# A change to a kernel

A Trainium2 kernel in raw Bass. Each change is traced through the code before it is run; then its result is given, and at the end why.

## The inputs

From the reference program:

~~~python
kernel_name = 'mk_adj_ffn_d2_adj_r2_2b304d'
~~~

The reference program's inputs, by name, type and shape:

~~~text
x: float32 [8192, 128]
adj: int32 [8192, 8192]
L0_gnn_W: float32 [128, 128]
L0_gnn_a: float32 [256, 1]
L0_ffn_W_gat: float32 [128, 16]
L0_ffn_att_src: float32 [4, 4]
L0_ffn_att_dst: float32 [4, 4]
L0_ffn_b_gat: float32 [16]
L0_ffn_ln_gamma: float32 [16]
L0_ffn_ln_beta: float32 [16]
L0_ffn_W1: float32 [4, 128, 256]
L0_ffn_b1: float32 [4, 256]
L0_ffn_W2: float32 [4, 256, 128]
L0_ffn_b2: float32 [4, 128]
L0_ffn_edge_index: int32 [2, 524288]
L1_gnn_W1: float32 [128, 128]
L1_gnn_b1: float32 [128]
L1_gnn_W2: float32 [128, 128]
L1_gnn_Ww: float32 [1, 128]
L1_gnn_bw: float32 [1]
L1_ffn_router_w: float32 [8, 128]
L1_ffn_w1: float32 [8, 341, 128]
L1_ffn_w2: float32 [8, 128, 341]
L1_ffn_w3: float32 [8, 341, 128]
~~~

## The kernel

This version passes the check below. Parts that the changes do not touch are left out, as marked.

~~~python
import math
from contextlib import ExitStack
import concourse.bass as bass
from concourse import mybir
ALU = mybir.AluOpType
ACT = mybir.ActivationFunctionType
AX = mybir.AxisListType
F32 = mybir.dt.float32
BF16 = mybir.dt.bfloat16
I32 = mybir.dt.int32
U16 = mybir.dt.uint16
U8 = mybir.dt.uint8
FP8 = mybir.dt.float8e4
P = 128
BANK = 512
EPS = 1e-5
# ... lines 17 to 23 left out
class Chain:
    def __init__(self, eng, sem):
        self.eng, self.sem, self.n = eng, sem, 0
    def __call__(self, ins):
        self.n += 1
        ins.then_inc(self.sem, 1)
        self.eng.wait_ge(self.sem, self.n)
class Phase:
# ... lines 32 to 41 left out
    def sbuf(self, name, shape, dtype=F32):
        return self.stack.enter_context(self.nc.sbuf_tensor(f"{self.tag}_{name}", shape, dtype))
    def psum(self, name, shape, dtype=F32):
        return self.stack.enter_context(self.nc.psum_tensor(f"{self.tag}_{name}", shape, dtype))
    def sem(self, name):
        sem = self.nc.alloc_semaphore(f"{self.tag}_{name}")
        self.taken.append(sem.num)
# ... lines 49 to 55 stand in the diff
    step(nc.vector.tensor_scalar(mean, mean, 1.0 / width, None, ALU.mult))
    step(nc.vector.tensor_tensor(Y[:], X[:], mean.unsqueeze(2).to_broadcast([P, T, width]), ALU.subtract))
    step(nc.vector.tensor_tensor(work, Y[:], Y[:], ALU.mult))
    step(nc.vector.tensor_reduce(var, work, AX.X, ALU.add))
    step(nc.vector.tensor_scalar(var, var, 1.0 / width, EPS, ALU.mult, ALU.add))
    nc.vector.tensor_copy(rstd, var).then_inc(rsqrt_ready, 1)
# ... lines 62 to 67 stand in the diff
        with nc.Block() as block:
            @block.gpsimd
            def _(pool):
# ... lines 71 to 75 left out
def project_l0(nc, ident, x, W, a, H, WD, work, srow, scol, dcol, low, levels):
    N, D = x.shape
    T = N // P
    G = T // 4
    with Phase(nc, "pj0") as ph:
        X = ph.sbuf("X", [P, T, D])
        XT = ph.sbuf("XT", [P, T, D])
        Wt = ph.sbuf("W", [P, D])
        WT = ph.sbuf("WT", [P, D])
# ... lines 85 to 91 stand in the diff
        ones = ph.sbuf("ones", [2, P])
# ... lines 93 to 100 stand in the diff
        with nc.Block() as block:
            @block.sync
            def _(sp):
                sp.dma_start(Wt[:], W).then_inc(w_in, 16)
                sp.dma_start(Wlast[:], W[D - 1:D, :].to_broadcast([P, D])).then_inc(last_in, 16)
                for s in range(2):
# ... lines 107 to 113 stand in the diff
                dve.wait_ge(last_in, 16)
# ... lines 115 to 130 stand in the diff
                step(nc.vector.tensor_copy(scol[:], both[:, :, 0]))
                dve.sem_inc(scol_ok, 1)
                step(nc.vector.tensor_copy(dcol[:], both[:, :, 1]))
# ... lines 134 to 145 left out
                step(nc.vector.tensor_scalar(lev[:], lev[:], 1.0, 1.0 / REACH, ALU.add, ALU.mult))
                step(nc.vector.tensor_scalar(lev[:], lev[:], 1.0, float(MOST_LEVELS), ALU.add, ALU.min))
                step(nc.vector.tensor_copy(levels[:], lev[:]))
# ... lines 149 to 155 stand in the diff
                act.dma_start(srow[0:N, :].rearrange("(t p) o -> t (p o)", p=P), srows[:]).then_inc(s_out, 16)
                act.dma_start(srow[N:, :].rearrange("(t p) o -> t (p o)", p=P), srows[0:4, :]).then_inc(s_out, 16)
                act.wait_ge(s_out, 32)
            @block.tensor
            def _(pe):
                pe.wait_ge(w_in, 48)
# ... lines 162 to 179 stand in the diff
                nc.tensor.transpose(PS[0:2, 7, 0:P], ext[:], ident[:]).then_inc(ext_turned, 1)
                pe.wait_ge(diag_ok, 1)
                nc.tensor.matmul(PS[:, 7, P:P + 2], ones[:], diag[:], start=True, stop=True).then_inc(all_ok, 1)
def project_edges(nc, ident, x, X, W_gat, att_src, att_dst, XT, tab):
    N, D = x.shape
    T = N // P
    G = T // 4
    HE = W_gat.shape[1]
    NH, NE = att_src.shape
    with Phase(nc, "pj1") as ph:
        Y = ph.sbuf("Y", [P, T, D])
        E = ph.sbuf("E", [P, T, D])
        Wg = ph.sbuf("Wg", [P, HE])
# ... lines 193 to 199 stand in the diff
        xt_ok, xt_out, h_ok, tab_ok, tab_out = ph.sems("xt_ok", "xt_out", "h_ok", "tab_ok", "tab_out")
        with nc.Block() as block:
            @block.sync
            def _(sp):
                sp.dma_start(Y[:], x.rearrange("(t p) d -> p t d", p=P)).then_inc(x_in, 16)
                sp.dma_start(Wg[:], W_gat).then_inc(w_in, 16)
                for k, v in enumerate((att_src, att_dst)):
                    sp.dma_start(att[:, k, :], v.rearrange("(o h) e -> o (h e)", o=1).to_broadcast([P, HE])).then_inc(w_in, 16)
# ... lines 208 to 211 left out
            def _(dve):
                step = Chain(dve, dve_step)
                nc.vector.tensor_scalar(E[:], X[:], 0.0, None, ALU.min).then_inc(neg_ok, 1)
                dve.wait_ge(x_in, 16)
# ... lines 216 to 227 stand in the diff
                dve.wait_ge(w_in, 48)
                for k in range(2):
                    step(nc.vector.tensor_tensor(prod[:], hrow.rearrange("p (t c) -> p t c", t=T),
                                                 att[:, k, :].unsqueeze(1).to_broadcast([P, T, HE]), ALU.mult))
                    step(nc.vector.tensor_reduce(rows[:, :, HE + k * NH:HE + (k + 1) * NH],
                                                 prod[:].rearrange("p t (h e) -> p t h e", h=NH), AX.X, ALU.add))
                dve.sem_inc(tab_ok, 1)
            @block.scalar
            def _(act):
# ... lines 237 to 261 stand in the diff
                        ins = nc.tensor.transpose(PS[:, g % 2, k * P:(k + 1) * P], Y[:, 4 * g + k, :], ident[:])
                    ins.then_inc(xt_ok, 1)
                    if g:
                        turned(g - 1)
                        project(g - 1)
                turned(G - 1)
                project(G - 1).then_inc(h_ok, 1)
def split_rows(nc, step, pos, rows_per, inv_rows, neg_rows, gap, q_int, rest, flip, q_out, idx_out):
    step(nc.vector.tensor_scalar(q_int, pos, inv_rows, None, ALU.mult))
    step(nc.vector.scalar_tensor_tensor(out=rest, in0=q_int, scalar=neg_rows, in1=pos, op0=ALU.mult, op1=ALU.add))
    step(nc.vector.scalar_tensor_tensor(out=flip, in0=rest, scalar=0.0, in1=q_int, op0=ALU.is_lt, op1=ALU.subtract))
    step(nc.vector.scalar_tensor_tensor(out=q_out, in0=rest, scalar=rows_per, in1=flip, op0=ALU.is_ge, op1=ALU.subtract))
    return nc.vector.scalar_tensor_tensor(out=idx_out, in0=q_out, scalar=gap, in1=pos, op0=ALU.mult, op1=ALU.add)
def sort_edges(nc, ident, edge_index, N, rec, plan, self_idx, self_rec, ctl, endi, cont, repeat, runs):
    E = edge_index.shape[1]
    CE = E // P
# ... lines 278 to 285 left out
    with Phase(nc, "sort") as ph:
# ... lines 287 to 293 left out
        before = ph.sbuf("before", [P, P])
# ... lines 295 to 300 left out
        with Phase(nc, "pack") as pk:
# ... lines 302 to 312 left out
            e_in, made, z_ok, step_p, dve_step, cnt_ok, tot_ok, fill_ok, fill_out = pk.sems(
# ... lines 314 to 457 left out
        with Phase(nc, "count") as pc:
# ... lines 459 to 469 left out
            hot, counted, hist_ok, tot_ok, base_ok, dve_step, zero_ok = pc.sems(
                "hot", "counted", "hist_ok", "tot_ok", "base_ok", "dve_step", "zero_ok")
            same_hot, same_counted, same_ok = pc.sems("same_hot", "same_counted", "same_ok")
            runs_clear, runs_out = pc.sems("runs_clear", "runs_out")
            clear = pc.sbuf("clear", [P, CHUNK, runs.shape[1]])
            HC = CE // 2
            with nc.Block() as block:
# ... lines 477 to 480 left out
                def _(sp):
                    rows = runs.rearrange("(p t) c -> p t c", p=P)
                    sp.wait_ge(runs_clear, 1)
                    with sp.Fori(0, LMAX // CHUNK) as i:
                        sp.dma_start(rows[:, bass.ds(i * CHUNK, CHUNK), :], clear[:]).then_inc(runs_out, 16)
# ... lines 486 to 542 left out
        with Phase(nc, "place") as pp:
# ... lines 544 to 560 left out
            hot, ttd, optd, ddd, hcopy, hupd, looked, placed, dve_step, id_ok = pp.sems(
# ... lines 562 to 668 left out
        pool.indirect_dma_start(rec, bass.IndirectOffsetOnAxis(ap=self_idx[:, f:f + 1], axis=0),
                                self_rec[:, f, :], None).then_inc(scat[f], 16)
# ... lines 671 to 701 left out
    T = score.shape[1]
# ... lines 703 to 714 left out
def gate_nodes(nc, ident, rec, tab, runs, ctl, endi, cont, repeat, b_gat, ln_gamma, ln_beta, gates, XT, W1, b1, W2, b2, y, YB, y_in):
    N, TW = tab.shape
    NE = gates.shape[1]
    HE = b_gat.shape[0]
    NH = HE // NE
    NF = N // P
    S = NH + HE
# ... lines 722 to 728 left out
    D, HID = W1.shape[1], W1.shape[2]
# ... lines 730 to 736 left out
    with Phase(nc, "gat") as ph:
# ... lines 738 to 740 left out
        after = ph.sbuf("after", [P, 2], I32)
        with Phase(nc, "runs") as pr:
# ... lines 743 to 758 left out
            first_in, after_in, after_ok, firsti_ok, rc_read, dve_step, ex_ok, exp_ok, run_ok, packed = pr.sems(
# ... lines 760 to 777 left out
            w_in, b2_clear, b2_in, b2_ok, h_ok, hid_ok, y_ok, y_used = pr.sems(
# ... lines 779 to 782 left out
            with nc.Block() as block:
# ... lines 784 to 823 left out
                def _(dve):
# ... lines 825 to 857 left out
                    with dve.Fori(0, pairs) as i:
                        step = LoopSteps(dve, dve_step, START + i * (2 * STEPS))
                        now = step.now
                        for b in range(2):
# ... lines 862 to 885 left out
                            dve.wait_ge(exp_ok, k + 1)
# ... lines 887 to 896 left out
                def _(act):
# ... lines 898 to 903 left out
                    def decays(k):
# ... lines 905 to 907 left out
                        nc.scalar.activation(decay[:, NH:S, 1:C1].rearrange("p (h e) c -> p h e c", h=NH),
                                             ex[:, 1].unsqueeze(2).to_broadcast([P, NH, NE, CK]), ACT.Exp).then_inc(exp_ok, 1)
                    def pack(i, b, k):
                        act.wait_ge(run_ok, k + 3)
                        act.wait_ge(rn_out[b], i * 16 + 16)
                        nc.scalar.copy(RN[b][:], RW[b][:, :, 1:C1].rearrange("p w c -> p c w")).then_inc(packed, 1)
                        act.wait_ge(packed, k + 3)
                        act.sem_inc(passed, 1)
                        act.dma_start(nv[:, bass.ds(k * CK, CK), :], RN[b][:]).then_inc(rn_out[b], 16)
                    def hidden(g, e):
                        for k in range(K):
                            act.wait_ge(h_ok, g * (NE * K) + e * K + k + 1)
                            nc.scalar.activation(HH[e % 2][k][:], HP[:, e % 2 * K + k, :], ACT.Gelu, bias=b1col[:, e, k:k + 1]).then_inc(hid_ok, 1)
                    def leave(g, e):
                        u, x = g * NE + e, (e - 1) % NE
                        act.wait_ge(y_ok, u + 1)
                        act.wait_ge(y_out[x], g * 16 + 16)
                        nc.scalar.copy(YS[x][:], YP[:, x % 2, :]).then_inc(y_used, 1)
# ... lines 926 to 928 left out
                    act.wait_ge(w_in, 16 * (1 + K + NE * K))
# ... lines 930 to 947 left out
                def _(pe):
                    def hidden(g, e):
                        for k in range(K):
# ... lines 951 to 953 left out
                            nc.tensor.matmul(HP[:, e % 2 * K + k, :], up[:, e, k * P:(k + 1) * P], XT[:, bass.ds(g * GQ, GQ), :],
                                             start=True, stop=True).then_inc(h_ok, 1)
                    def output(g, e):
# ... lines 957 to 965 left out
                        ins.then_inc(y_ok, 1)
                    pe.wait_ge(b2_ok, 1)
                    pe.sem_inc(y_ok, 1)
                    pe.wait_ge(w_in, 16 * (1 + K + NE * K))
# ... lines 970 to 980 left out
        with Phase(nc, "carry") as pc:
# ... lines 982 to 997 left out
            dve_step, ends_ok, turned_ok, ex_ok, exp_ok, handed_ok, back_ok, spread_ok, placed, run_in, counted = pc.sems(
                "dve_step", "ends_ok", "turned_ok", "ex_ok", "exp_ok", "handed_ok", "back_ok", "spread_ok", "placed", "run_in", "counted")
            with nc.Block() as block:
                @block.vector
                def _(dve):
# ... lines 1003 to 1028 left out
                    dve.wait_ge(exp_ok, 1)
# ... lines 1030 to 1036 left out
                def _(act):
                    act.wait_ge(ex_ok, 1)
                    nc.scalar.activation(ex[:], ex[:], ACT.Exp).then_inc(exp_ok, 1)
# ... lines 1040 to 1060 left out
                def _(pool):
                    nc.gpsimd.iota(count[:], pattern=[[1, P]], base=0, channel_multiplier=0,
                                   allow_small_or_imprecise_dtypes=True).then_inc(counted, 1)
                    for f in range(NF):
                        pool.indirect_dma_start(RE[:, f, :], None, runs, bass.IndirectOffsetOnAxis(ap=endi[:, f:f + 1], axis=0)).then_inc(run_in, 16)
                    pool.wait_ge(run_in, 16 * NF)
        with Phase(nc, "node") as pn:
# ... lines 1068 to 1075 left out
            agg = pn.sbuf("agg", [P, NF, HE])
            tmp = pn.sbuf("tmp", [P, NF, HE])
            small = pn.sbuf("small", [P, 3, NF])
# ... lines 1079 to 1084 left out
            same_in = pn.sem("same_in")
            par_in, dve_step, ex_ok, exp_ok, var_ok, sqrt_ok, top_ok, top_exp, gates_ok, gates_out = pn.sems(
                "par_in", "dve_step", "ex_ok", "exp_ok", "var_ok", "sqrt_ok", "top_ok", "top_exp", "gates_ok", "gates_out")
            with nc.Block() as block:
                @block.sync
                def _(sp):
                    for k, v in enumerate((b_gat, ln_gamma, ln_beta)):
                        sp.dma_start(par[:, k, :], v.rearrange("(o c) -> o c", o=1).to_broadcast([P, HE])).then_inc(par_in, 16)
                    sp.dma_start(lastrow[:], tab[N - 1:N, :].to_broadcast([P, TW])).then_inc(same_in, 16)
                    sp.dma_start(owna[:], tab.rearrange("(p f) c -> p f c", p=P)[:, :, HE + NH:TW]).then_inc(same_in, 16)
# ... lines 1095 to 1098 left out
                def _(dve):
# ... lines 1100 to 1104 left out
                    def row(k):
# ... lines 1106 to 1110 left out
                    step(nc.vector.tensor_tensor(owna[:], owna[:], lastrow[:, HE:HE + NH].unsqueeze(1).to_broadcast([P, NF, NH]), ALU.add))
# ... lines 1112 to 1115 left out
                    step(nc.vector.tensor_tensor(ex[:, 2], vl[:], mm[:], ALU.subtract))
                    step(nc.vector.tensor_tensor(ex[:, 0], RE[:, :, 0:NH], mm[:], ALU.subtract))
                    step(nc.vector.tensor_tensor(ex[:, 1], cm[:], mm[:], ALU.subtract))
                    dve.sem_inc(ex_ok, 1)
                    dve.wait_ge(exp_ok, 1)
# ... lines 1121 to 1126 left out
                    step(nc.vector.reciprocal(sm[:], sm[:]))
                    step(nc.vector.tensor_tensor(heads(agg[:]), heads(RE[:, :, 2 * NH:W]), over(ex[:, 0]), ALU.mult))
                    step(nc.vector.tensor_tensor(heads(tmp[:]), CE[:, S + NH:2 * S, :].rearrange("p (h e) f -> p f h e", h=NH), over(ex[:, 1]), ALU.mult))
                    step(nc.vector.tensor_tensor(agg[:], agg[:], tmp[:], ALU.add))
                    step(nc.vector.tensor_tensor(heads(tmp[:]), over(vl[:]), heads(lastrow[:, 0:HE].unsqueeze(1).to_broadcast([P, NF, HE])), ALU.mult))
                    step(nc.vector.tensor_tensor(agg[:], agg[:], tmp[:], ALU.add))
# ... lines 1133 to 1139 stand in the diff
                    step(nc.vector.tensor_scalar(sc[:], sc[:], 1.0 / NH, None, ALU.mult))
                    top_two(nc, step, sc[:], left[:], [sel[0][:], sel[1][:]], best, free[:])
                    nc.vector.tensor_tensor(g2[:, 1, :], best[:, 1, :], best[:, 0, :], ALU.subtract).then_inc(top_ok, 1)
                    dve.wait_ge(top_exp, 1)
                    step(nc.vector.tensor_scalar(g2[:, 0, :], g2[:, 1, :], 1.0, None, ALU.add))
                    step(nc.vector.reciprocal(g2[:, 0, :], g2[:, 0, :]))
# ... lines 1146 to 1150 left out
                def _(act):
                    act.wait_ge(ex_ok, 1)
                    nc.scalar.activation(ex[:], ex[:], ACT.Exp).then_inc(exp_ok, 1)
                    act.wait_ge(var_ok, 1)
                    nc.scalar.activation(small[:, 1, :], small[:, 2, :], ACT.Sqrt).then_inc(sqrt_ok, 1)
# ... lines 1156 to 1158 left out
class LoopSteps:
    def __init__(self, eng, sem, base=0):
        self.eng, self.sem, self.base, self.n = eng, sem, base, 0
    def __call__(self, ins):
        self.n += 1
        ins.then_inc(self.sem, 1)
        return self.base + self.n
    def now(self, ins):
        self.eng.wait_ge(self.sem, self(ins))
def attend_leaky(nc, adj, adjT, H, WD, srow, scol, dcol, low, levels, prop, ident, beside):
    D = prop.shape[2]
    T = prop.shape[1] - 4
    N = T * P
    D1 = D + 1
    RT = 4
    R = RT * P
# ... lines 1175 to 1192 left out
    with Phase(nc, "at0") as ph:
# ... lines 1194 to 1206 left out
        todo = ph.sbuf("todo", [P, T + RT])
        agg = ph.sbuf("agg", [P, R])
        res = ph.sbuf("res", [P, RT, D1])
        st = ph.sbuf("st", [P, 3, RT])
        mean = ph.sbuf("mean", [P, D])
# ... lines 1212 to 1216 left out
        start_ok, sum_ok, sum_out, mean_ok, mean_out, dve_step, passed = ph.sems(
            "start_ok", "sum_ok", "sum_out", "mean_ok", "mean_out", "dve_step", "passed")
        turned, relud, made, mult, agg_out, projected, res_out, ev_ok, exp_ok, q_ok, q_out = ph.sems(
            "turned", "relud", "made", "mult", "agg_out", "projected", "res_out", "ev_ok", "exp_ok", "q_ok", "q_out")
        h_ok, low_ok, s_in = ph.sems("h_ok", "low_ok", "s_in")
        copied = [ph.sem("copied_act"), ph.sem("copied_dve")]
        in_b = [ph.sem(f"in{b}") for b in range(NBUF)]
        stored = [ph.sem(f"stored{b}") for b in range(NAT)]
# ... lines 1225 to 1237 left out
        with nc.Block() as block:
# ... lines 1239 to 1242 left out
            def _(sp):
                def row(i):
# ... lines 1245 to 1250 left out
                def body(l, i, following):
# ... lines 1252 to 1255 left out
                    sp.dma_start(qs[:], row(i + 1)).then_inc(s_in, 16)
# ... lines 1257 to 1261 left out
                with sp.Fori(0, n) as l:
                    sp.wait_ge(q_ok, l * (NB + 1) + 1)
                    sp.sem_inc(passed, 1)
                    sp.dma_start(qs[:], row(0)).then_inc(s_in, 16)
# ... lines 1266 to 1269 left out
            def _(act):
                def level_start(l):
                    act.wait_ge(ev_ok, l + 1)
                    nc.scalar.activation(flat[:], flat[:], ACT.Exp, scale=0.01)
                    nc.scalar.activation(steep[:], ev[:], ACT.Exp, scale=0.99).then_inc(exp_ok, 1)
# ... lines 1275 to 1284 left out
                def copy(q, v):
                    c = v // VC
                    act.wait_ge(stored[c % NAT], q * (16 * C // NAT) + 16 * (c // NAT) + 16)
                    act.wait_ge(turned, q * V + v + 1 + NBUF * VC)
                    nc.scalar.copy(AT[c % NAT][:, 2 * (v % VC):2 * (v % VC) + 2, :], TP[v % 2][:]).then_inc(copied[0], 1)
# ... lines 1290 to 1293 left out
                def lift(q, e):
                    act.wait_ge(mult, q * V + NBUF)
                    act.wait_ge(projected, e + 1)
                    nc.scalar.copy(agg[:], OUT[:]).then_inc(agg_out, 1)
# ... lines 1298 to 1319 left out
            def _(dve):
                def level_start(l):
# ... lines 1322 to 1329 left out
                    dve.wait_ge(exp_ok, l + 1)
                    step.now(nc.vector.tensor_tensor(H[:], H[:], flat[:].unsqueeze(2).to_broadcast([P, T, D]), ALU.mult))
                    dve.sem_inc(h_ok, 1)
# ... lines 1333 to 1348 left out
                def copy(q, v):
                    c = v // VC
                    dve.wait_ge(stored[c % NAT], q * (16 * C // NAT) + 16 * (c // NAT) + 16)
                    dve.wait_ge(turned, q * V + v + 1 + NBUF * VC)
                    nc.vector.tensor_copy(AT[c % NAT][:, 2 * (v % VC):2 * (v % VC) + 2, :], TP[v % 2][:]).then_inc(copied[1], 1)
# ... lines 1354 to 1377 left out
                def level_end(l):
                    step = LoopSteps(dve, dve_step, START + AT_LEVEL + l * (AT_LEVEL + (NB + 1) * IN_BODY) + NB * IN_BODY)
                    finish(step, l * (NB + 1) + NB, slice(T, T + RT))
# ... lines 1381 to 1386 left out
                nc.vector.memset(enough[:, 0:RT], 0.0)
# ... lines 1388 to 1392 left out
                step(nc.vector.memset(todo[:], 1.0))
                step.now(nc.vector.memset(prop[:], 0.0))
                dve.wait_ge(sum_ok, 1)
                nc.vector.tensor_scalar(agg[:, 0:P], OUT[:, 0:P], 1.0 / N, None, ALU.mult).then_inc(sum_out, 1)
                dve.wait_ge(mean_ok, 1)
                nc.vector.tensor_copy(mean[:], RES[:, 0, 0, 0:D]).then_inc(mean_out, 1)
# ... lines 1399 to 1407 stand in the diff
                    c = v // VC
                    if v % VC == 0:
                        pe.wait_ge(in_b[c % NBUF], q * (64 * C // NBUF) + 64 * (c // NBUF) + 64)
                    x = copier((v - 2) % V)
                    pe.wait_ge(copied[x], q * PER_BLOCK[x] + (copies(v - 2)[x] if v >= 2 else copies(V + v - 2)[x] - PER_BLOCK[x]) + 1)
                def turn(v):
                    c = v // VC
                    for k in range(2):
                        for t in range(RT):
# ... lines 1417 to 1419 left out
                def multiply(q, e, v):
# ... lines 1421 to 1423 left out
                    for k in range(2):
                        u = 2 * v + k
                        ins = nc.tensor.matmul(OUT[:], H[:, u, :], PT[v % NBUF][:, k, :], start=(u == 0), stop=(u == T - 1))
                    ins.then_inc(mult, 1)
                def project(e):
                    pe.wait_ge(agg_out, e + 1)
                    pe.wait_ge(res_out, e + 1)
                    for t in range(RT):
                        ins = nc.tensor.matmul(RES[:, t // 2, t % 2, 0:D1], agg[:, t * P:(t + 1) * P], WD[:], start=True, stop=True)
# ... lines 1433 to 1444 left out
                for k in range(T):
                    ins = nc.tensor.matmul(OUT[:, 0:P], H[:, k, :], one[:], start=(k == 0), stop=(k == T - 1))
                ins.then_inc(sum_ok, 1)
                pe.wait_ge(sum_out, 1)
                nc.tensor.matmul(RES[:, 0, 0, 0:D], agg[:, 0:P], WD[:, 0:D], start=True, stop=True).then_inc(mean_ok, 1)
# ... lines 1450 to 1458 left out
                nested(pe, lambda l: (pe.wait_ge(h_ok, l + 1), pe.sem_inc(passed, 1)), body, lambda l: project(l * (NB + 1) + NB))
def project_l1(nc, X, H, work, row_w, dcol, low, levels, ident, W1, b1, W2, Ww, bw):
    T, D = X.shape[1], X.shape[2]
    G = T // 4
    HID = W1.shape[0]
    with Phase(nc, "pj2") as ph:
        FT = [ph.sbuf(f"FT{k}", [P, 4, D]) for k in range(2)]
        W = ph.sbuf("W", [HID, 2, D])
        wcol = ph.sbuf("wcol", [HID, 1])
# ... lines 1468 to 1474 stand in the diff
        diag = ph.sbuf("diag", [3, 3])
        ones = ph.sbuf("ones", [3, P])
        lev = ph.sbuf("lev", [1, 1])
        PS = ph.psum("ps", [P, 5, BANK])
        w_in, rep_ok, c_ok, c_out, var_ok, sqrt_ok, dve_step, h_ok, t_ok, t_out, d_ok = ph.sems(
            "w_in", "rep_ok", "c_ok", "c_out", "var_ok", "sqrt_ok", "dve_step", "h_ok", "t_ok", "t_out", "d_ok")
        ext_ok, turned_ok, diag_ok, all_ok, u_ok = ph.sems("ext_ok", "turned_ok", "diag_ok", "all_ok", "u_ok")
        with nc.Block() as block:
            @block.sync
            def _(sp):
                sp.dma_start(wcol[:], Ww.rearrange("o h -> h o")).then_inc(w_in, 16)
                sp.dma_start(W[:, 0, :], W1).then_inc(w_in, 16)
                sp.dma_start(W[:, 1, :], W2).then_inc(w_in, 16)
                sp.dma_start(bias[:, 0:1], b1.rearrange("(h o) -> h o", o=1)).then_inc(w_in, 16)
                sp.dma_start(bias[:, 1:2], bw.rearrange("(o c) -> o c", o=1).to_broadcast([P, 1])).then_inc(w_in, 16)
            @block.vector
            def _(dve):
                step = Chain(dve, dve_step)
                dve.wait_ge(w_in, 80)
                nc.vector.tensor_copy(wrep[:], wcol[:].to_broadcast([HID, P])).then_inc(rep_ok, 1)
# ... lines 1495 to 1507 stand in the diff
                step(nc.vector.tensor_scalar(scol[:], both[:, :, 0], bias[:, 2:3], None, ALU.add))
                step(nc.vector.tensor_copy(dcol[:], both[:, :, 1]))
# ... lines 1510 to 1525 left out
                step(nc.vector.tensor_scalar(row_w[:], scol[:], ext[:, 2:3], -LEVEL, ALU.subtract, ALU.max))
                dve.sem_inc(u_ok, 1)
# ... lines 1528 to 1534 stand in the diff
            def _(pe):
                pe.wait_ge(rep_ok, 1)
                for k in range(2):
# ... lines 1538 to 1546 stand in the diff
                            ins = nc.tensor.transpose(PS[:, g % 2, k * P:(k + 1) * P], H[:, 4 * g + k, :], ident[:])
                        ins.then_inc(t_ok, 1)
                    if g:
                        m = g - 1
                        pe.wait_ge(t_out, m + 1)
                        for t in range(4 * m, 4 * m + 4):
                            ins = nc.tensor.matmul(PS[:, 2, 2 * t:2 * t + 2], FT[m % 2][:, t % 4, :], c12[:], start=True, stop=True)
                        ins.then_inc(d_ok, 1)
# ... lines 1555 to 1558 left out
def attend_levels(nc, adjT, X, F, row_w, dcol, low, levels, ident):
    T, D = F.shape[1], F.shape[2]
# ... lines 1561 to 1570 left out
    with Phase(nc, "at1") as ph:
# ... lines 1572 to 1575 left out
        todo = ph.sbuf("todo", [P, T])
# ... lines 1577 to 1580 left out
        used, fin, dve_step, ev_ok, exp_ok, left_ok, part_ok, split_ok, passed = ph.sems(
            "used", "fin", "dve_step", "ev_ok", "exp_ok", "left_ok", "part_ok", "split_ok", "passed")
        in_b = [ph.sem(f"in{b}") for b in range(NBUF)]
# ... lines 1584 to 1593 left out
        with nc.Block() as block:
# ... lines 1595 to 1626 left out
            def _(act):
                def level_start(l):
                    act.wait_ge(ev_ok, l + 1)
                    nc.scalar.activation(ev[:], ev[:], ACT.Exp).then_inc(exp_ok, 1)
# ... lines 1631 to 1638 left out
            def _(dve):
                def level_start(l):
# ... lines 1641 to 1644 left out
                    dve.wait_ge(exp_ok, l + 1)
# ... lines 1646 to 1657 left out
                def finish(step, i, q, g, x):
# ... lines 1659 to 1670 left out
                    row = X[:, t, :].rearrange("p a d -> p (a d)")
# ... lines 1672 to 1685 left out
def route_l1(nc, ident, X, router_w, w1, w2, w3, up, gate, down, slots, tiles):
    T, D = X.shape[1], X.shape[2]
# ... lines 1688 to 1693 left out
    NJ = tiles.shape[2]
# ... lines 1695 to 1697 left out
    with Phase(nc, "rt") as ph:
        Y = ph.sbuf("Y", [P, T, D + 2])
        FT = [ph.sbuf(f"FT{b}", [P, 4, D]) for b in range(2)]
# ... lines 1701 to 1704 left out
        st6 = ph.sbuf("st6", [P, T, 6])
        small = ph.sbuf("small", [P, 4, T])
# ... lines 1707 to 1732 left out
        row = ph.sbuf("row", [1, 4, NJ])
        PS = ph.psum("ps", [P, 7, BANK])
        w_in, var_ok, sqrt_ok, dve_step, y_ok, t_ok, t_out, l_ok, ex_ok, exp_ok = ph.sems(
            "w_in", "var_ok", "sqrt_ok", "dve_step", "y_ok", "t_ok", "t_out", "l_ok", "ex_ok", "exp_ok")
        r_ok, r_out, turned, up_out, gate_out, down_out = ph.sems("r_ok", "r_out", "turned", "up_out", "gate_out", "down_out")
        made, pool_step, both_ok, rank_ok, dest_ok, again_ok, count_ok, zeroed = ph.sems(
            "made", "pool_step", "both_ok", "rank_ok", "dest_ok", "again_ok", "count_ok", "zeroed")
        scat = [[ph.sem(f"scat{k}_{s}") for s in range(NQ)] for k in range(2)]
        n_w = 2 + 2 * K
        with nc.Block() as block:
            @block.sync
            def _(sp):
                sp.dma_start(rw[:], router_w).then_inc(w_in, 16)
                for dst, w in ((W13[0], w1), (W13[1], w3)):
                    for k, (o, n) in enumerate(parts):
                        sp.dma_start(dst[0:n, :, k, :], w[:, o:o + n, :].rearrange("e h c -> h e c")).then_inc(w_in, 16)
                sp.dma_start(W2[:], w2.rearrange("e c h -> c e h")).then_inc(w_in, 16)
# ... lines 1750 to 1752 left out
                for e in range(NE):
                    n = sp.value_load(cnti[0:1, 0, e:e + 1], min_val=0, max_val=N)
                    sp.dma_start(slots[bass.ds(n + e * REGION, BANK), :].rearrange("(p q) c -> p q c", q=4), zero[:]).then_inc(zeroed, 16)
                sp.wait_ge(zeroed, 16 * (NE + 1))
            @block.gpsimd
            def _(pool):
# ... lines 1759 to 1774 left out
                def scatter(k, s):
                    for t in range(QT):
                        pool.indirect_dma_start(slots, bass.IndirectOffsetOnAxis(ap=dest[:, s, k, t:t + 1], axis=0),
                                                Y[:, s * QT + t, :], None).then_inc(scat[k][s], 16)
# ... lines 1779 to 1789 left out
            def _(pe):
# ... lines 1791 to 1801 left out
                def logits(s):
                    for h in range(GQ + 1):
                        g = s * GQ + h
                        if h < GQ:
                            pe.wait_ge(y_ok, g + 1)
                            if g >= 2:
                                pe.wait_ge(t_out, g - 1)
                            for k in range(4):
                                ins = nc.tensor.transpose(PS[:, g % 2, k * P:(k + 1) * P], Y[:, 4 * g + k, 0:D], ident[:])
                            ins.then_inc(t_ok, 1)
                        if h:
                            pe.wait_ge(t_out, g)
# ... lines 1814 to 1817 left out
                pe.wait_ge(w_in, 16 * n_w)
# ... lines 1819 to 1830 left out
            def _(act):
                act.wait_ge(r_ok, 1)
                nc.scalar.copy(rwT[:], PS[:, 6, 0:NE]).then_inc(r_out, 1)
                act.wait_ge(var_ok, 1)
                nc.scalar.activation(small[:, 2, :], small[:, 1, :], ACT.Sqrt).then_inc(sqrt_ok, 1)
                for s in range(NQ):
                    for g in range(s * GQ, (s + 1) * GQ):
                        act.wait_ge(t_ok, g + 1)
                        if g >= 2:
                            act.wait_ge(l_ok, g // GQ)
                        nc.scalar.copy(FT[g % 2][:], PS[:, g % 2, :].rearrange("p (t d) -> p t d", d=D)).then_inc(t_out, 1)
                    act.wait_ge(ex_ok, s + 1)
                    nc.scalar.activation(prob[:], prob[:], ACT.Exp).then_inc(exp_ok, 1)
# ... lines 1844 to 1851 left out
            def _(dve):
# ... lines 1853 to 1926 left out
                mean, var, rstd, odd = (small[:, k, :] for k in range(4))
# ... lines 1928 to 1952 left out
def experts(nc, tag, X, XT, G, hidden, up, down, gate=None, b1=None, b2=None, gates=None, out=None):
    T, D = X.shape[1], X.shape[2]
# ... lines 1955 to 1961 left out
    with Phase(nc, tag) as ph:
# ... lines 1963 to 1969 left out
        in_ok, one_ok, h_ok, silu_ok, hid_ok, y_ok, y_used, x_out = ph.sems(
# ... lines 1971 to 2067 left out
def experts_routed(nc, ident, X, F, hidden, weights, slots, tiles, y, out):
    T, D = X.shape[1], X.shape[2]
# ... lines 2070 to 2081 left out
    with Phase(nc, "ex1") as ph:
# ... lines 2083 to 2094 left out
        turned, xs_ok, h_ok, silu_ok, hid_ok, y_ok, ys_ok, meta_ok, passed, x_out = ph.sems(
# ... lines 2096 to 2101 left out
        with nc.Block() as block:
# ... lines 2103 to 2186 left out
            def _(act):
# ... lines 2188 to 2191 left out
                def copy(j, b):
                    act.wait_ge(turned, j + 1)
                    nc.scalar.copy(XS[b][:], TP[:]).then_inc(xs_ok, 1)
# ... lines 2195 to 2250 left out
def combine_l0(nc, X, gates, y, YB, y_in):
    T, D = X.shape[1], X.shape[2]
# ... lines 2253 to 2257 left out
    with Phase(nc, "cmb") as ph:
        G = ph.sbuf("G", [P, T, NE])
# ... lines 2260 to 2282 left out
def graph_network(nc, x, adj, L0_gnn_W, L0_gnn_a, L0_ffn_W_gat, L0_ffn_att_src, L0_ffn_att_dst, L0_ffn_b_gat,
# ... lines 2284 to 2286 left out
    N, D = x.shape
    T = N // P
    NE0, NE1 = L0_ffn_W1.shape[0], L1_ffn_w1.shape[0]
    HID1 = L1_ffn_w1.shape[1]
    NH, HE = L0_ffn_att_src.shape[0], L0_ffn_b_gat.shape[0]
    CHUNK = 32
    LMAX = (-(-(L0_ffn_edge_index.shape[1] + N) // (P * CHUNK)) + 1) * CHUNK
    def dram(name, shape, dtype=F32):
# ... lines 2295 to 2306 left out
    with Phase(nc, "top") as top:
# ... lines 2308 to 2317 left out
        X = wide[:, 4:, :]
        with Phase(nc, "g0") as ph:
            H = ph.sbuf("H", [P, T, D])
# ... lines 2321 to 2326 left out
            attend_leaky(nc, adj, adjT, H, WD, srow, scol, dcol, low, levels, wide, ident,
                         beside=lambda pool, at: scatter_records(nc, pool, at, rec, plan, self_idx, self_rec, ctl))
        with Phase(nc, "f0") as ph:
            XT = ph.sbuf("XT", [P, T, D])
# ... lines 2331 to 2368 left out
~~~

## The check

Each version is built for the chip and then run in the instruction-level simulator with its race detector on. The run must end, and the outputs must be finite and agree with the reference within bounds. A version can fail by a data race, a semaphore race, a deadlock, NaN or inf, wrong values, a read of memory that it has not written, or a refusal by the build. The simulator fills memory that was never written with NaN and refuses most reads of bytes that still belong to an earlier tile.

## Change 1, to the kernel above

~~~diff
--- before.py
+++ after.py
@@ -49,7 +49,7 @@
         return sem
     def sems(self, *names):
         return [self.sem(n) for n in names]
-def norm_rows(nc, dve, step, X, Y, work, small, rsqrt_ready, sqrt_done, width):
+def norm_whole(nc, dve, step, X, Y, work, small, rsqrt_ready, sqrt_done, width):
     T = X.shape[1]
     mean, var, rstd = small[:, 0, :], small[:, 1, :], small[:, 2, :]
     step(nc.vector.tensor_reduce(mean, X[:], AX.X, ALU.add))
@@ -62,6 +62,28 @@
     dve.wait_ge(sqrt_done, 1)
     step(nc.vector.reciprocal(rstd, var))
     step(nc.vector.tensor_tensor(Y[:], Y[:], rstd.unsqueeze(2).to_broadcast([P, T, width]), ALU.mult))
+def norm_rows(nc, dve, step, X, Y, st6, small, rsqrt_ready, sqrt_done, width, rows_ok, beside=None):
+    T = X.shape[1]
+    mean, var, rstd, odd = (small[:, k, :] for k in range(4))
+    for t in range(T):
+        if beside is not None:
+            beside(t)
+        ins = nc.vector.bn_stats(st6[:, t, :], X[:, t, :])
+    step(ins)
+    step(nc.vector.tensor_tensor(odd, st6[:, :, 1], st6[:, :, 4], ALU.subtract))
+    step(nc.vector.tensor_tensor(odd, odd, odd, ALU.mult))
+    step(nc.vector.tensor_tensor(var, st6[:, :, 2], st6[:, :, 5], ALU.add))
+    step(nc.vector.scalar_tensor_tensor(out=var, in0=odd, scalar=width / 4.0, in1=var, op0=ALU.mult, op1=ALU.add))
+    step(nc.vector.tensor_scalar(var, var, 1.0 / width, EPS, ALU.mult, ALU.add))
+    dve.sem_inc(rsqrt_ready, 1)
+    step(nc.vector.tensor_tensor(mean, st6[:, :, 1], st6[:, :, 4], ALU.add))
+    step(nc.vector.tensor_scalar(mean, mean, 0.5, None, ALU.mult))
+    dve.wait_ge(sqrt_done, 1)
+    step(nc.vector.reciprocal(rstd, rstd))
+    for t in range(T):
+        ins = nc.vector.tensor_scalar(Y[:, t, :], X[:, t, :], mean[:, t:t + 1], rstd[:, t:t + 1], ALU.subtract, ALU.mult)
+        if t % 4 == 3:
+            ins.then_inc(rows_ok, 1)
 def make_identity(nc, ident):
     with Phase(nc, "id") as ph:
         zeroed, made = ph.sems("zeroed", "made")
@@ -85,7 +107,8 @@
         a2 = ph.sbuf("a2", [P, 2])
         wa = ph.sbuf("wa", [P, 2])
         srows = ph.sbuf("srows", [T, P])
-        small = ph.sbuf("small", [P, 3, T])
+        small = ph.sbuf("small", [P, 4, T])
+        st6 = ph.sbuf("st6", [P, T, 6])
         ext = ph.sbuf("ext", [P, 2])
         ext2 = ph.sbuf("ext2", [2, 1])
         diag = ph.sbuf("diag", [2, 2])
@@ -93,8 +116,9 @@
         lev = ph.sbuf("lev", [1, 1])
         ext_ok, ext_turned, diag_ok, all_ok = ph.sems("ext_ok", "ext_turned", "diag_ok", "all_ok")
         PS = ph.psum("ps", [P, 8, BANK])
-        x_in, w_in, var_ok, sqrt_ok, dve_step, xn_ok, wt_ok, wt_out, wa_ok, wa_out = ph.sems(
-            "x_in", "w_in", "var_ok", "sqrt_ok", "dve_step", "xn_ok", "wt_ok", "wt_out", "wa_ok", "wa_out")
+        w_in, var_ok, sqrt_ok, dve_step, xn_ok, wt_ok, wt_out, wa_ok, wa_out = ph.sems(
+            "w_in", "var_ok", "sqrt_ok", "dve_step", "xn_ok", "wt_ok", "wt_out", "wa_ok", "wa_out")
+        x_in = [ph.sem(f"x_in{q}") for q in range(4)]
         xt_ok, xt_out, d_ok, last_in = ph.sems("xt_ok", "xt_out", "d_ok", "last_in")
         scol_ok, s_turned, s_rows, s_out = ph.sems("scol_ok", "s_turned", "s_rows", "s_out")
         Wlast = ph.sbuf("Wlast", [P, D])
@@ -107,7 +131,7 @@
                     sp.dma_start(a2[:, s:s + 1], a[s * D:(s + 1) * D, :]).then_inc(w_in, 16)
                 xv = x.rearrange("(t p) d -> p t d", p=P)
                 for q in range(4):
-                    sp.dma_start(X[:, q * T // 4:(q + 1) * T // 4, :], xv[:, q * T // 4:(q + 1) * T // 4, :]).then_inc(x_in, 16)
+                    sp.dma_start(X[:, q * T // 4:(q + 1) * T // 4, :], xv[:, q * T // 4:(q + 1) * T // 4, :]).then_inc(x_in[q], 16)
             @block.vector
             def _(dve):
                 step = Chain(dve, dve_step)
@@ -115,16 +139,13 @@
                 dve.wait_ge(w_in, 48)
                 step(nc.vector.tensor_tensor(WD[:, 0:D], Wt[:], Wlast[:], ALU.subtract))
                 step(nc.vector.tensor_copy(WD[:, D:D + 1], ident[:, D - 1:D]))
-                dve.wait_ge(x_in, 64)
-                norm_rows(nc, dve, step, X, H, work, small, var_ok, sqrt_ok, D)
-                nc.vector.tensor_copy(small[:, 2, 0:1], small[:, 1, 0:1]).then_inc(xn_ok, 1)
                 dve.wait_ge(wt_ok, 1)
                 nc.vector.tensor_copy(WT[:], PS[:, 7, 0:D]).then_inc(wt_out, 1)
                 dve.wait_ge(wa_ok, 1)
                 nc.vector.tensor_copy(wa[:], PS[:, 7, 128:130]).then_inc(wa_out, 1)
-                for g in range(G):
-                    dve.wait_ge(xt_ok, g + 1)
-                    nc.vector.tensor_copy(XT[:, 4 * g:4 * g + 4, :], PS[:, g % 2, :].rearrange("p (t d) -> p t d", t=4)).then_inc(xt_out, 1)
+                norm_rows(nc, dve, step, X, H, st6, small, var_ok, sqrt_ok, D, xn_ok,
+                          beside=lambda t: dve.wait_ge(x_in[t // (T // 4)], 16) if t % (T // 4) == 0 else None)
+                dve.wait_ge(xt_ok, G)
                 step(nc.vector.memset(H[:, :, D - 1], 1.0))
                 dve.wait_ge(d_ok, G)
                 both = PS[:, 6, 0:2 * T].rearrange("p (t k) -> p t k", k=2)
@@ -149,7 +170,10 @@
             @block.scalar
             def _(act):
                 act.wait_ge(var_ok, 1)
-                nc.scalar.activation(small[:, 1, :], small[:, 2, :], ACT.Sqrt).then_inc(sqrt_ok, 1)
+                nc.scalar.activation(small[:, 2, :], small[:, 1, :], ACT.Sqrt).then_inc(sqrt_ok, 1)
+                for g in range(G):
+                    act.wait_ge(xt_ok, g + 1)
+                    nc.scalar.copy(XT[:, 4 * g:4 * g + 4, :], PS[:, g % 2, :].rearrange("p (t d) -> p t d", t=4)).then_inc(xt_out, 1)
                 act.wait_ge(s_turned, 1)
                 nc.scalar.copy(srows[:], PS[0:T, 5, 0:P]).then_inc(s_rows, 1)
                 act.wait_ge(s_rows, 1)
@@ -162,18 +186,22 @@
                 nc.tensor.transpose(PS[:, 7, 0:D], Wt[:], ident[:]).then_inc(wt_ok, 1)
                 pe.wait_ge(wt_out, 1)
                 nc.tensor.matmul(PS[:, 7, 128:130], WT[:], a2[:], start=True, stop=True).then_inc(wa_ok, 1)
-                pe.wait_ge(xn_ok, 1)
                 pe.wait_ge(wa_out, 1)
+                def scores(g):
+                    pe.wait_ge(xt_out, g + 1)
+                    for k in range(4):
+                        ins = nc.tensor.matmul(PS[:, 6, 2 * (4 * g + k):2 * (4 * g + k) + 2], XT[:, 4 * g + k, :], wa[:], start=True, stop=True)
+                    ins.then_inc(d_ok, 1)
                 for g in range(G):
+                    pe.wait_ge(xn_ok, g + 1)
                     if g >= 2:
                         pe.wait_ge(xt_out, g - 1)
                     for k in range(4):
                         ins = nc.tensor.transpose(PS[:, g % 2, k * P:(k + 1) * P], H[:, 4 * g + k, :], ident[:])
                     ins.then_inc(xt_ok, 1)
-                    pe.wait_ge(xt_out, g + 1)
-                    for k in range(4):
-                        ins = nc.tensor.matmul(PS[:, 6, 2 * (4 * g + k):2 * (4 * g + k) + 2], XT[:, 4 * g + k, :], wa[:], start=True, stop=True)
-                    ins.then_inc(d_ok, 1)
+                    if g:
+                        scores(g - 1)
+                scores(G - 1)
                 pe.wait_ge(scol_ok, 1)
                 nc.tensor.transpose(PS[0:T, 5, 0:P], scol[:], ident[:]).then_inc(s_turned, 1)
                 pe.wait_ge(ext_ok, 1)
@@ -193,7 +221,8 @@
         att = ph.sbuf("att", [P, 2, HE])
         rows = ph.sbuf("rows", [P, T, HE + 2 * NH])
         prod = ph.sbuf("prod", [P, T, HE])
-        small = ph.sbuf("small", [P, 3, T])
+        small = ph.sbuf("small", [P, 4, T])
+        st6 = ph.sbuf("st6", [P, T, 6])
         PS = ph.psum("ps", [P, 4, BANK])
         x_in, w_in, neg_ok, exp_ok, var_ok, sqrt_ok, dve_step, y_ok = ph.sems(
             "x_in", "w_in", "neg_ok", "exp_ok", "var_ok", "sqrt_ok", "dve_step", "y_ok")
@@ -216,12 +245,7 @@
                 step(nc.vector.scalar_tensor_tensor(out=X[:], in0=X[:], scalar=0.0, in1=Y[:], op0=ALU.max, op1=ALU.add))
                 dve.wait_ge(exp_ok, 1)
                 step(nc.vector.scalar_tensor_tensor(out=X[:], in0=E[:], scalar=-1.0, in1=X[:], op0=ALU.add, op1=ALU.add))
-                norm_rows(nc, dve, step, X, Y, E[:], small, var_ok, sqrt_ok, D)
-                dve.sem_inc(y_ok, 1)
-                for g in range(G):
-                    if g % 2:
-                        dve.wait_ge(xt_ok, g + 1)
-                        nc.vector.tensor_copy(XT[:, 4 * g:4 * g + 4, :], PS[:, g % 2, :].rearrange("p (t d) -> p t d", t=4)).then_inc(xt_out, 1)
+                norm_rows(nc, dve, step, X, Y, st6, small, var_ok, sqrt_ok, D, y_ok)
                 dve.wait_ge(h_ok, 1)
                 hrow = PS[:, 2:4, :].rearrange("p b c -> p (b c)")
                 nc.vector.tensor_copy(rows[:, :, 0:HE], hrow.rearrange("p (t c) -> p t c", t=T))
@@ -237,25 +261,22 @@
                 act.wait_ge(neg_ok, 1)
                 nc.scalar.activation(E[:], E[:], ACT.Exp).then_inc(exp_ok, 1)
                 act.wait_ge(var_ok, 1)
-                nc.scalar.activation(small[:, 1, :], small[:, 2, :], ACT.Sqrt).then_inc(sqrt_ok, 1)
-                for g in range(0, G, 2):
+                nc.scalar.activation(small[:, 2, :], small[:, 1, :], ACT.Sqrt).then_inc(sqrt_ok, 1)
+                for g in range(G):
                     act.wait_ge(xt_ok, g + 1)
-                    nc.scalar.copy(XT[:, 4 * g:4 * g + 4, :], PS[:, g % 2, :].rearrange("p (t d) -> p t d", t=4)).then_inc(exp_ok, 1)
+                    nc.scalar.copy(XT[:, 4 * g:4 * g + 4, :], PS[:, g % 2, :].rearrange("p (t d) -> p t d", t=4)).then_inc(xt_out, 1)
             @block.tensor
             def _(pe):
-                pe.wait_ge(y_ok, 1)
                 pe.wait_ge(w_in, 48)
                 def turned(g):
-                    if g % 2:
-                        pe.wait_ge(xt_out, g // 2 + 1)
-                    else:
-                        pe.wait_ge(exp_ok, g // 2 + 2)
+                    pe.wait_ge(xt_out, g + 1)
                 def project(g):
                     for t in range(4 * g, 4 * g + 4):
                         o = t * HE
                         ins = nc.tensor.matmul(PS[:, 2 + o // BANK, o % BANK:o % BANK + HE], XT[:, t, :], Wg[:], start=True, stop=True)
                     return ins
                 for g in range(G):
+                    pe.wait_ge(y_ok, g + 1)
                     if g >= 2:
                         turned(g - 2)
                     for k in range(4):
@@ -1133,7 +1154,7 @@
                     step(nc.vector.tensor_tensor(heads(agg[:]), heads(agg[:]), over(sm[:]), ALU.mult))
                     dve.wait_ge(par_in, 48)
                     step(nc.vector.tensor_tensor(agg[:], agg[:], row(0), ALU.add))
-                    norm_rows(nc, dve, step, agg, agg, tmp[:], small, var_ok, sqrt_ok, HE)
+                    norm_whole(nc, dve, step, agg, agg, tmp[:], small, var_ok, sqrt_ok, HE)
                     step(nc.vector.tensor_tensor(agg[:], agg[:], row(1), ALU.mult))
                     step(nc.vector.tensor_tensor(agg[:], agg[:], row(2), ALU.add))
                     step(nc.vector.tensor_reduce(sc[:], agg[:].rearrange("p f (h e) -> p f e h", h=NH), AX.X, ALU.add))
@@ -1399,9 +1420,8 @@
                 copy(0, 0)
                 copy(0, 1)
                 n = nested(dve, level_start, body, level_end)
-                with dve.Fori(0, T) as t:
-                    row = prop[:, bass.ds(t + RT, 1), :].rearrange("p a d -> p (a d)")
-                    nc.vector.scalar_tensor_tensor(out=row, in0=mean[:], scalar=todo[:, bass.ds(t + RT, 1)], in1=row, op0=ALU.mult, op1=ALU.add)
+                for t in range(T):
+                    ins = nc.vector.scalar_tensor_tensor(out=prop[:, t + RT, :], in0=mean[:], scalar=todo[:, t + RT:t + RT + 1], in1=prop[:, t + RT, :], op0=ALU.mult, op1=ALU.add)
             @block.tensor
             def _(pe):
                 def room(q, v):
@@ -1468,7 +1488,8 @@
         wrep = ph.sbuf("wrep", [HID, P])
         bias = ph.sbuf("bias", [P, 3])
         c12 = ph.sbuf("c12", [D, 2])
-        small = ph.sbuf("small", [P, 3, T])
+        small = ph.sbuf("small", [P, 4, T])
+        st6 = ph.sbuf("st6", [P, T, 6])
         scol = ph.sbuf("scol", [P, T])
         ext = ph.sbuf("ext", [P, 3])
         ext3 = ph.sbuf("ext3", [3, 1])
@@ -1495,13 +1516,9 @@
                 dve.wait_ge(c_ok, 1)
                 nc.vector.tensor_tensor(bias[:, 2:3], PS[:, 3, 2:3], bias[:, 1:2], ALU.add)
                 nc.vector.tensor_copy(c12[:], PS[:, 3, 0:2]).then_inc(c_out, 1)
-                norm_rows(nc, dve, step, X, H, work, small, var_ok, sqrt_ok, D)
-                dve.sem_inc(h_ok, 1)
+                norm_rows(nc, dve, step, X, H, st6, small, var_ok, sqrt_ok, D, h_ok)
                 for g in range(G):
-                    dve.wait_ge(t_ok, g + 1)
-                    if g >= 2:
-                        dve.wait_ge(d_ok, g - 1)
-                    nc.vector.tensor_copy(FT[g % 2][:], PS[:, g % 2, :].rearrange("p (t d) -> p t d", d=D)).then_inc(t_out, 1)
+                    dve.wait_ge(h_ok, g + 1)
                     nc.vector.tensor_tensor(X[:, 4 * g:4 * g + 4, :], X[:, 4 * g:4 * g + 4, :], H[:, 4 * g:4 * g + 4, :], ALU.add)
                 dve.wait_ge(d_ok, G)
                 both = PS[:, 2, 0:2 * T].rearrange("p (t k) -> p t k", k=2)
@@ -1528,7 +1545,12 @@
             @block.scalar
             def _(act):
                 act.wait_ge(var_ok, 1)
-                nc.scalar.activation(small[:, 1, :], small[:, 2, :], ACT.Sqrt).then_inc(sqrt_ok, 1)
+                nc.scalar.activation(small[:, 2, :], small[:, 1, :], ACT.Sqrt).then_inc(sqrt_ok, 1)
+                for g in range(G):
+                    act.wait_ge(t_ok, g + 1)
+                    if g >= 2:
+                        act.wait_ge(d_ok, g - 1)
+                    nc.scalar.copy(FT[g % 2][:], PS[:, g % 2, :].rearrange("p (t d) -> p t d", d=D)).then_inc(t_out, 1)
                 act.wait_ge(u_ok, 1)
                 nc.scalar.activation(row_w[:], row_w[:], ACT.Exp)
             @block.tensor
@@ -1538,9 +1560,9 @@
                     nc.tensor.matmul(PS[:, 3, k:k + 1], W[:, k, :], wcol[:], start=True, stop=True)
                 nc.tensor.matmul(PS[:, 3, 2:3], wrep[:], bias[:, 0:1], start=True, stop=True).then_inc(c_ok, 1)
                 pe.wait_ge(c_out, 1)
-                pe.wait_ge(h_ok, 1)
                 for g in range(G + 1):
                     if g < G:
+                        pe.wait_ge(h_ok, g + 1)
                         if g >= 2:
                             pe.wait_ge(t_out, g - 1)
                         for k in range(4):
~~~

### Trace

1. Hunks in order.
   - `norm_rows` is renamed `norm_whole`. A new `norm_rows` uses `bn_stats`, `st6`, a four-row `small`, and a `rows_ok` count per four rows.
   - `project_l0`: `st6`, four `x_in` semaphores, WT/wa copies moved ahead of the norm, XT copies moved to ScalarE, `xn_ok` counted per group, `scores(g)` delayed by one group.
   - `project_edges`: the same norm, all XT copies on ScalarE with `xt_out`, `y_ok` per group.
   - `gate_nodes`: calls `norm_whole`.
   - `attend_leaky`: the final `Fori` becomes a Python loop.
   - `project_l1`: the new norm, FT copies on ScalarE, `h_ok` per group.

2. Arithmetic of the new norm. Are the right fields read? `bn_stats` writes six numbers per row. The code takes 1 and 4 as the half means, and 2 and 5 as the half sums of squared deviations. With equal halves of width/2, the total is M2a + M2b + (ma-mb)^2 * width/4. That is `scalar=width / 4.0` added to `var`. Multiplying by 1/width and adding EPS gives the variance, and the mean is half the sum of 1 and 4. D is 128 (`Wt` is `[P, D]` loaded from W and transposed with `ident`), so the halves are equal. The Trainium skill does not describe this instruction's output; `route_l1` already has `st6` of `[P, T, 6]` and the same four-way `small` split, which fits this layout. The values come out right on this reading.

3. Handshake for the square root. The vector engine finishes `var` under `step`, then `dve.sem_inc(rsqrt_ready, 1)`. `step` has already waited for completion, so the sequencer increment is not early. ScalarE runs `activation(small[:, 2, :], small[:, 1, :], ACT.Sqrt)` in all three callers. Meanwhile the vector engine touches only row 0 and `st6`. It then waits on `sqrt_done`, and `reciprocal(rstd, rstd)` reads row 2. Rows 0, 1, 2 and 3 do not collide.

4. Ordering inside the vector engine. Only the last `bn_stats` is waited on, by `step(ins)`. The Trainium skill states that the VectorE queue is strict FIFO and that a plain DRAIN does not make a read after write safe. Here the wait on the last instruction's completion stands between writers and reader, and earlier ones precede it in the pipe. The `tensor_scalar` rows read `mean` and `rstd`, both closed by `step`. The two pointer scalars are both fp32, so they share one dtype, as the engine requires. The rows write disjoint parts of Y, and X is not Y in these three calls.

5. `project_l0` loads. With T = 16, for example, T // 4 is 4. `beside` waits at t = 0, 4, 8, 12 on `x_in[0]`..`x_in[3]`, each reaching 16 from exactly one DMA. Quarter q covers rows 4q to 4q+3, so no row is read before it lands. Separate semaphores also avoid the skill's warning about two DMAs in flight sharing an intermediate count. No other printed line waits on the old single `x_in`.

6. `project_l0` start on TensorE. Could moving WT/wa before the norm make a cycle? PE waits `w_in` 48 (Wt plus two a2 slices), transposes into bank 7 and increments `wt_ok`. The vector engine copies and increments `wt_out`; PE multiplies into bank 7 columns 128:130; the vector engine copies `wa`. None of these needs X. PE then waits for `wa_out` and `xn_ok`. No cycle, and bank 7 accesses alternate under semaphores.

7. `project_l0` groups, G = 4.
   - g=0: `xn_ok`>=1, four transposes into bank 0, `xt_ok`=1.
   - g=1: `xn_ok`>=2, bank 1, then `scores(0)` waits `xt_out`>=1 and writes bank 6.
   - g=2: `xt_out`>=1 already frees bank 0; transposes, then `scores(1)` needs 2.
   - g=3: `xt_out`>=2; then `scores(2)`, and `scores(3)` after the loop, `d_ok`=4.

   ScalarE waits `xt_ok` g+1 and reads bank g%2. PE writes that bank again only after that copy's completion increment. In between, PE writes the other bank or bank 6, so no bank is shared. `wa` is guarded by `wa_out`.

8. H reuse. Could the memset of `H[:, :, D - 1]` overtake the transposes or the row writes? `dve.wait_ge(xt_ok, G)` requires the last transpose, itself behind `xn_ok` = G. Both sets are finished. Bank 6 is read only after `d_ok` G.

9. `project_edges`. `exp_ok` now gets one increment, and the remaining printed wait is `dve.wait_ge(exp_ok, 1)`. `turned(g)` waits `xt_out` g+1, which ScalarE now raises for every g, even and odd alike. g=2 needs `xt_out`>=1 before bank 0 is rewritten; `project(G-1)` follows `turned(G-1)`. Y first holds x and is read by the `op1=ALU.add` instruction under `step`; the norm overwrites it later. PE waits `y_ok` g+1 before its transpose, and `y_ok` receives exactly G increments.

10. `project_l1`. PE waits `h_ok` g+1, and at g=2 also `t_out`>=1. ScalarE at g=2 waits `d_ok`>=1, meaning `FT[0]` has been read. PE reaches its multiply for m=0 at g=1, needing only `t_out`>=1. No circle forms: transposes of g=2 need `t_out` 1, multiply m=1 needs `t_out` 2, ScalarE's g=2 copy needs `t_ok` 3 and `d_ok` 1. At g = G there is only the multiply.

11. The X update in `project_l1`. `X += H` for group g waits `h_ok` g+1 on the vector engine itself, so the H rows have landed. The normalizing reads of X for those rows are complete too. H is only read by PE and the vector engine then. `h_ok` has two waiting engines but one incrementing engine, and every increment is a `then_inc` on one of that engine's `tensor_scalar` rows, which complete in order, so no alternative increments can satisfy a wait.

12. `gate_nodes`. `norm_whole` copies `var` to `rstd` (row 2); ScalarE there still does `activation(small[:, 1, :], small[:, 2, :], ACT.Sqrt)`, and `reciprocal(rstd, var)` follows. Its `small` remains `[P, 3, NF]`, which matches.

13. `attend_leaky` tail. t runs 0..T-1, rows RT..T+3 of `prop`, whose middle size is T+4; `todo` has T+RT columns. Each iteration updates its own row in place, elementwise. Whether the level end closes its writes of `todo` and `prop` is in left-out lines; the old loop's first iteration needed the same closure. `ins` is unused, and no counter depended on it.

14. Space and leftovers. `st6` adds 24T bytes and `small` 4T bytes per partition, small. Three more semaphores go through `ph.sem`. Unused `work` is harmless.

15. Forecast: no fault was found. The riskiest new access is ScalarE reading banks 0 and 1 while PE refills them, closed by `pe.wait_ge(xt_out, g - 1)` and its counterparts `turned(g - 2)` and `pe.wait_ge(t_out, g - 1)`. The residual doubt is in the left-out lines before the unrolled tail.

Verdict before the run: it passes the check (chance of passing: 88 in 100).

### Result

The version passed the check. It also gave the right result on a Trainium2 chip.

## Why change 1 passed

A near version failed with a data race:

~~~text
RaceCondition: Single-core race (core 0)
READ(top_F) without proper synchronization with prior op WRITE(top_F) which is DVE instruction #3755, but this READ is only synchronized with DVE instructions through #3754.
Prior Instruction I-6316 : DVE TensorScalarPtr wait:S[pj2_dve_step]>=9 out=[dt.float32@top_F_set:[[8192, 128], [1, 128]]] in=[dt.float32@top_X_set+512:[[8704, 128], [1, 128]], dt.float32@pj2_small_set:[[256, 128], [1, 1]], dt.float32@pj2_small_set+128:[[256, 128], [1, 1]]] op0=AluOpType.subtract reverse0=False op1=AluOpType.mult reverse1=False apply_transpose=False is_tensor_scalar_addr=False is_scalar_tensor_tensor=False is_tensor_tensor_scan=False negate_second_output=False 
[cut]
~~~

From that version to this one:

~~~diff
--- before.py
+++ after.py
@@ -1519,4 +1519,5 @@
                 norm_rows(nc, dve, step, X, H, st6, small, var_ok, sqrt_ok, D, h_ok)
                 for g in range(G):
+                    dve.wait_ge(h_ok, g + 1)
                     nc.vector.tensor_tensor(X[:, 4 * g:4 * g + 4, :], X[:, 4 * g:4 * g + 4, :], H[:, 4 * g:4 * g + 4, :], ALU.add)
                 dve.wait_ge(d_ok, G)
~~~

The weakest place is `project_l1`. The old code waited with `step` after writing all of H. The new `norm_rows` ends with one `tensor_scalar` per row and only `ins.then_inc(rows_ok, 1)` on every fourth row, with no wait. The next vector instructions add H into X. `dve.wait_ge(h_ok, g + 1)` orders each add behind the fourth row write of its group, and the in-order vector queue covers the three rows before it.

The near version lacks exactly that line. Its message names a DVE `TensorScalarPtr` writing `top_F` at offset 0, reading X and two `pj2_small` scalars after `pj2_dve_step` reached 9. That is the t = 0 row write, since `norm_rows` makes nine `step` calls. The reader is cut from the message; it is likely the first `tensor_tensor` with `H[:, 4 * g:4 * g + 4, :]`, synchronised only through #3754.

The deciding rule is the one the message applies: to the race detector, VectorE issue order and the DRAIN do not make a same-engine read after write safe, here not even with other row writes in between; the skill's VectorE page says so of the DRAIN, but measures stale reads only between two consecutive DVE ops. The near version on a chip is not run. In `project_l0` the memset of H stands behind `dve.wait_ge(xt_ok, G)`.

The trace in hindsight. The forecast was right. Step 11 decided it: it names the `h_ok` wait on the vector engine itself, the one line the near version lacks. Step 15 instead ranked the ScalarE reads of banks 0 and 1 as riskiest. Step 7's "G = 4" is false: the message's `pj2_small` row stride of 256 is 4 times T, so T is 64 and G is 16; the alternation holds for 16 groups alike. Step 2 took the `bn_stats` field layout from `route_l1`, a guess that the correct result supports. Step 13 rested on left-out lines before the unrolled tail; the pass settles that doubt for the check and the correct chip run agrees.

To carry over. When a helper's final waited instruction is replaced by per-group increments, check every later reader on the same engine as well as on others: each needs a wait that covers the count of its own group, or a draining barrier before it, or on the same engine an explicit drain, because VectorE issue order does not make a read after write safe.
